# A change to a kernel

A Trainium2 kernel in raw Bass. Each change is traced through the code before it is run; then its result is given, and at the end why.

## The inputs

From the reference program:

~~~python
kernel_name = 'mk_seq_postln_d2_jaxref_r4_7f6b8a'
~~~

The reference program's inputs, by name, type and shape:

~~~text
L0_attn_x: float32 [2, 1024, 512]
L0_attn_wq: float32 [512, 512]
L0_attn_wk: float32 [512, 512]
L0_attn_wv: float32 [512, 512]
L0_attn_wo: float32 [512, 512]
L0_attn_lambda_q1: float32 [16]
L0_attn_lambda_k1: float32 [16]
L0_attn_lambda_q2: float32 [16]
L0_attn_lambda_k2: float32 [16]
L0_attn_subln_w: float32 [32]
L0_ffn_gate_w: int32 [2048, 512]
L0_ffn_gate_scale: float32 [2048]
L0_ffn_up_w: int32 [2048, 512]
L0_ffn_up_scale: float32 [2048]
L0_ffn_down_w: int32 [512, 2048]
L0_ffn_down_scale: float32 [512]
L1_attn_Wq: float32 [512, 512]
L1_attn_Wk: float32 [128, 512]
L1_attn_Wv: float32 [128, 512]
L1_attn_Wo: float32 [512, 512]
L1_attn_lambda_q1: float32 [16]
L1_attn_lambda_k1: float32 [16]
L1_attn_lambda_q2: float32 [16]
L1_attn_lambda_k2: float32 [16]
L1_attn_ln_w: float32 [32]
L1_ffn_weight: float32 [512, 512]
L1_ffn_scale_weight: float32 [512]
L1_ffn_bias: float32 [512]
~~~

## The kernel

This version passes the check below. Parts that the changes do not touch are left out, as marked.

~~~python
import math
from contextlib import ExitStack
import concourse.bass as bass
from concourse import mybir
F32 = mybir.dt.float32
BF16 = mybir.dt.bfloat16
I32 = mybir.dt.int32
F32R = mybir.dt.float32r
ALU = mybir.AluOpType
ACT = mybir.ActivationFunctionType
AX = mybir.AxisListType
ds = bass.ds
P = 128
B, T, D = 2, 1024, 512
TOK = B * T
KD = D // P
CH = 512
NCH = TOK // CH
NT = TOK // P
HD = 16
VD = 2 * HD
NH = D // VD
KV_HEADS = 4
PARTS = 2
# ... lines 25 to 28 left out
SROWS = len(Q_PART) * HD
FROWS = SROWS + 2
HALF = P // 2
STACK_LOADS = 2 * (len(Q_PART) + len(K_PART))
KT = T // P
QC = T // CH
QPC = CH // P
HEADS = B * NH
SBUF_ALIGN = 32
GT = 2
GROUPS = FT // GT
GROUP_BUFFERS = 2
H_SIZE = GROUP_BUFFERS * GT * CH
WRITTEN_OUT = 6
GW = KD * GT * P
EPS = 1e-5
LAMBDA_INIT = 0.8 - 0.6 * math.exp(-0.3 * 12)
# ... lines 46 to 56 stand in the diff
class Layer:
    def __init__(self, name, k_dims, v_dims, causal, pattern, first_pairs, copied_after):
        self.name, self.k_dims, self.v_dims, self.causal = name, k_dims, v_dims, causal
        self.k_heads = 2 if k_dims == D else 1
        self.q_tiles, self.k_tiles = D // P, k_dims // P
        self.units = NCH * (self.q_tiles + self.k_tiles)
        tiles = list(range(self.q_tiles + self.k_tiles))
        early = [0, self.q_tiles] + [m for m in tiles if m not in (0, self.q_tiles)]
        self.tile = [(c, m) for c in range(NCH) for m in (early if c else tiles)]
        self.steps = [(qc, kt, max(0, kt - QPC * qc) * P if causal else 0)
                      for qc in range(QC) for kt in range(QPC * (qc + 1) if causal else KT)]
        self.pairs = []
        for qt in range(KT):
            keys = (qt + 1) * P if causal else T
            for kc in range(-(-keys // CH)):
                self.pairs.append((qt, kc, min(CH, keys - kc * CH), causal and kc == qt // QPC))
        self.masking = [u for u, x in enumerate(self.pairs) if x[3]]
        self.qc_last = [max(s for s, x in enumerate(self.steps) if x[0] == qc) for qc in range(QC)]
        self.pattern, self.first_pairs, self.copied_after = pattern, first_pairs, copied_after
        self.items = self.projections() + self.heads()
# ... lines 77 to 93 stand in the diff
            out.append(item)
            if shift_at == i:
                out.append(("shift", 0))
            while i >= start and at * (len(work) - start) < self.first_pairs * (i + 1 - start):
                out.append(("pair", *divmod(at, len(self.pairs))))
                at += 1
                if at == len(self.pairs):
                    shift_at = i + 1
# ... lines 102 to 129 stand in the diff
    def masked_before(self, n, u):
        at = self.masking.index(u)
        return (n, self.masking[at - 1]) if at else (n - 1, self.masking[-1])
    def v_column(self, n):
        tile = (n // NH) * KT
        col = (n % NH) * VD if self.v_dims == D else ((n % NH) // (NH // KV_HEADS)) * VD
# ... lines 136 to 144 stand in the diff
        self.offset = -(-nc.sbuf_base // SBUF_ALIGN) * SBUF_ALIGN
        self.whole = ctx.enter_context(nc.sbuf_tensor(name, [P, size], F32))
    def taken_by(self, user, shape, dtype, at=0):
        return self.nc.alloc_sbuf_tensor_at(f"{self.name}_{user}", shape, dtype, offset=self.offset + 4 * at)
class Split:
    def __init__(self, hi, lo):
        self.hi, self.lo = hi, lo
    def __getitem__(self, at):
        return Split(self.hi[at], self.lo[at])
def product(pe, out, terms, start=True, stop=True):
    passes = [x for lhs, rhs in terms for x in ((lhs.hi, rhs.hi), (lhs.hi, rhs.lo), (lhs.lo, rhs.hi))]
    for i, (lhs, rhs) in enumerate(passes):
        last = pe.matmul(out, lhs, rhs, start=start and i == 0, stop=stop and i == len(passes) - 1)
    return last
def wait_from_first(engine, semaphore, count):
    if not isinstance(count, int) or count > 0:
        engine.wait_ge(semaphore, count)
def attention_phase(nc, L, xT, q_parts_d, k_parts_d, v_sb, attn_area, w_first, neg_lambda, C, early_q, early_k, loads, w_d=None,
                    x_stage=None, xT_d=None):
    S, U, KH, MT = len(L.steps), len(L.pairs), L.k_heads, L.q_tiles + L.k_tiles
    PAIRS = HEADS // 2
    widths = [D, L.k_dims, L.v_dims]
    first_load = xT_d is not None
    attn = attn_area.whole
    with ExitStack() as ctx:
        sb = lambda n, s, d: ctx.enter_context(nc.sbuf_tensor(f"{L.name}_{n}", s, d))
        ps = lambda n, s, d: ctx.enter_context(nc.psum_tensor(f"{L.name}_{n}", s, d))
        sem = lambda n: ctx.enter_context(nc.semaphore(f"{L.name}_{n}"))
        w_at = [KD * sum(widths[:i]) for i in range(3)]
        staged = [attn_area.whole[:, w_first + at:w_first + at + KD * x].rearrange("p (k n) -> p k n", k=KD)
                  for at, x in zip(w_at, widths)]
        w_area = Area(ctx, nc, f"{L.name}_w_hi", max(KD * sum(widths), PRING * 2 * CH + CH + 2 * QPC * VD))
        w = [Split(w_area.taken_by(f"w{n}", [P, KD, x], F32R, at),
                   attn_area.taken_by(f"{L.name}_w{n}_lo", [P, KD, x], F32R, w_first + at))
             for n, at, x in zip("qkv", w_at, widths)]
        part = [[sb(f"part{r}{i}", [P, CH], F32R) for i in range(PARTS)] for r in range(PART_BUFFERS)]
        q = [early_q] + [xT.hi[:, 2 * (i % 2):2 * (i % 2) + 2, (i // 2) * T:(i // 2 + 1) * T] for i in range(PAIR_RING)]
# ... lines 182 to 188 stand in the diff
        shift = sb("shift", [P, 2 * KT], F32)
        shift_rows = [sb(f"shift_rows{i}", [2 * KT, P], F32R) for i in range(2)]
# ... lines 191 to 201 stand in the diff
            w_in, x_in = [None, sem("w_in1"), sem("w_in2")], [None] + [sem(f"x_in{c}") for c in range(1, NCH)]
            pool_hi, pool_lo = sem("pool_hi"), sem("pool_lo")
        split_hi, split_lo = sem("split_hi"), sem("split_lo")
        qk_done, v_done, v_kept = sem("qk_done"), sem("v_done"), sem("v_kept")
        part_hi, part_lo = sem("part_hi"), sem("part_lo")
        stored = [sem(f"stored{r}") for r in range(PART_BUFFERS)]
        q_in = [sem(f"q_in{i}") for i in range(PAIR_RING + 1)]
        shift_in = sem("shift_in")
        ready = sem("ready")
        scored, exped, masked, summed, out_copied = (sem("scored"), sem("exped"), sem("masked"), sem("summed"),
                                                     sem("out_copied"))
        filled, freed = sem("filled"), sem("freed")
        shift_made, shift_copied = sem("shift_made"), sem("shift_copied")
        out_recip, out_kept = sem("out_recip"), sem("out_kept")
# ... lines 216 to 218 left out
        if first_load:
            jobs += [(x_stage[:, i, 0:CH], xT[:, i, 0:CH], None) for i in range(KD)]
# ... lines 221 to 223 left out
        def slot(p):
            return 1 + (p - 1) % PAIR_RING if p else 0
        def pair_loaded(p):
            uses = (p - 1) // PAIR_RING + 1 if p else 1
            return 16 * (2 * KH + STACK_LOADS * uses)
        def diagonal(s):
            qc, kt, _ = L.steps[s]
            return L.causal and kt >= QPC * qc
        def selected(n, s):
            return n * sum(diagonal(i) for i in range(S)) + sum(diagonal(i) for i in range(s + 1))
        @block.sync
        def _(sp):
            def load(p):
                i = slot(p)
                if p == 0:
# ... lines 239 to 245 stand in the diff
                for sub in range(2):
                    for at in range(len(Q_PART)):
                        rows = slice(HALF * sub + at * HD, HALF * sub + (at + 1) * HD)
                        kept = slice(Q_PART[at] * HD, (Q_PART[at] + 1) * HD)
                        first = 4 * p + sub
                        sp.dma_start(q[i][rows, :, :].bitcast(F32), q_parts_d[first:first + 3:2, kept, :].rearrange("s r t -> r s t")
                                     ).then_inc(q_in[i], 16)
                        kept = slice(K_PART[at] * HD, (K_PART[at] + 1) * HD)
                        heads = slice(first, first + 3, 2) if KH == 2 else slice(p, p + 1)
                        sp.dma_start(k[i][rows, :, :].bitcast(F32), k_parts_d[heads, kept, :].rearrange("s r t -> r s t")
                                     ).then_inc(q_in[i], 16)
                    if p <= PAIR_RING:
                        for h in range(KH):
                            sp.dma_start(k[i][HALF * sub + SROWS:HALF * sub + FROWS, h, :].bitcast(F32),
                                         ones_rows[:, :].bitcast(F32)).then_inc(q_in[i], 16)
            def shift_row(n):
                sp.wait_ge(shift_copied, 2 * (n + 1))
                for sub in range(2):
                    for i in range(2):
                        row = HALF * sub + SROWS + i
                        sp.dma_start(q[slot(n // 2)][row:row + 1, n % 2, :].bitcast(F32),
                                     shift_rows[i][sub * KT:(sub + 1) * KT, :].bitcast(F32)).then_inc(shift_in, 16)
            def load_w(i):
                sp.dma_start(staged[i], w_d[i].rearrange("(k p) n -> p k n", p=P)).then_inc(w_in[i], 16)
            def load_x(c):
                cols = slice(c * CH, (c + 1) * CH)
                sp.dma_start(x_stage[:, :, cols], xT_d.rearrange("(k p) n -> p k n", p=P)[:, :, cols]
                             ).then_inc(x_in[c], 16)
            def store(u):
                c, m = L.tile[u]
                dst, mm, dims = (q_parts_d, m, D) if m < L.q_tiles else (k_parts_d, m - L.q_tiles, L.k_dims)
                first = (c // QC) * (dims // HD) + mm * (P // HD)
                sp.wait_ge(part_lo, u + 1)
                for i in range(PARTS):
                    sp.dma_start(dst[first:first + P // HD, i * HD:(i + 1) * HD, (c % QC) * CH:(c % QC + 1) * CH],
                                 part[u % PART_BUFFERS][i][:, :].bitcast(F32)).then_inc(stored[u % PART_BUFFERS], 16)
            def wait_stored(units):
                for r in range(PART_BUFFERS):
                    sp.wait_ge(stored[r], 16 * PARTS * len(range(r, units, PART_BUFFERS)))
# ... lines 285 to 289 left out
            for what, *at in L.items:
                if what == "unit":
# ... lines 292 to 296 left out
                elif what == "values" and at[0] in (NT // B - 1, NT // B + QPC - 1):
                    load(1 + at[0] // (NT // B))
                elif what == "score":
# ... lines 300 to 302 left out
            wait_stored(L.units)
            load(3)
            load(4)
            for n in range(1, HEADS):
                shift_row(n)
                if n >= 4 and n % 2 == 0 and n // 2 - 1 + PAIR_RING < PAIRS:
                    load(n // 2 - 1 + PAIR_RING)
            sp.wait_ge(shift_in, 64 * HEADS)
        @block.gpsimd
        def _(pool):
            pool.memset(ones_rows[:, :].bitcast(F32), 1.0).then_inc(ready, 1)
            if L.causal:
                pool.memset(mask[:, :], 0.0).then_inc(mask_made, 1)
                pool.wait_ge(mask_made, 1)
                pool.affine_select(out=mask[:, CH - P:CH], in_=mask[:, CH - P:CH], compare_op=ALU.is_ge, fill=MASKED,
                                   base=0, pattern=[[-1, P]], channel_multiplier=1).then_inc(mask_made, 1)
            if first_load:
                for c in range(1, NCH):
                    pool.wait_ge(x_in[c], 16)
                    for i in range(KD):
                        at = (slice(None), i, slice(c * CH, (c + 1) * CH))
                        pool.tensor_copy(xT.hi[at], x_stage[at]).then_inc(pool_hi, 1)
                        pool.wait_ge(pool_hi, (c - 1) * KD + i + 1)
                        pool.tensor_tensor(xT.lo[at], x_stage[at], xT.hi[at], ALU.subtract).then_inc(pool_lo, 1)
            for n in range(HEADS):
                for s in range(S):
# ... lines 329 to 335 stand in the diff
                    pool.wait_ge(summed, 2 * S)
                    for dst, src in loads:
                        pool.dma_start(dst, src).then_inc(loaded, 16)
# ... lines 339 to 381 stand in the diff
                first, final = kt == 0, s == L.qc_last[qc]
                if step == 0:
                    pe.wait_ge(v_kept, NT)
                if first and n + qc:
                    pe.wait_ge(out_copied, QC * n + qc)
# ... lines 387 to 393 stand in the diff
                    for i, lhs in enumerate((v, ones[:, :])):
                        r0 = (2 * sub + i) * VD
                        summing = pe.matmul(p_out[r0:r0 + VD, off:CH], lhs, prob[step % PRING][:, sub, off:CH],
                                            start=first, stop=final)
# ... lines 398 to 408 stand in the diff
                    pe.wait_ge(split_lo, qk_jobs)
                if first_load and c and m == 0:
# ... lines 411 to 428 stand in the diff
                if what == "unit":
                    unit(*at)
                elif what == "values":
# ... lines 432 to 437 stand in the diff
                    sum_up(*at)
                elif what == "turn":
                    turn(*at)
                else:
                    turn_shift(*at)
        @block.scalar
        def _(act):
            def copy_out(n, qc):
                act.wait_ge(summed, n * S + L.qc_last[qc] + 1)
                if n + qc:
# ... lines 448 to 460 stand in the diff
                    act.wait_ge(came, 16)
                act.activation(to.hi, src, ACT.Copy).then_inc(split_hi, 1)
            for what, *at in L.items:
                if what == "unit":
                    u = at[0]
# ... lines 466 to 509 stand in the diff
            def copy_shift(n):
                turned = p_ring[0:2 * KT, L.bank_at["shift", n] % RING, 0:P]
                dve.wait_ge(filled, L.filled_at["shift", n])
                if n:
                    dve.wait_ge(shift_in, 64 * n)
                dve.tensor_copy(shift_rows[0][:, :], turned).then_inc(shift_copied, 1)
                dve.wait_ge(shift_copied, 2 * n + 1)
                dve.tensor_tensor(shift_rows[1][:, :], turned, shift_rows[0][:, :], ALU.subtract
                                  ).then_inc(shift_copied, 1)
                dve.wait_ge(shift_copied, 2 * (n + 1))
                dve.sem_inc(freed, 1)
            def keep(n, qc):
                kept, bank = QC * n + qc, L.bank_at["turn", n, qc]
                dve.wait_ge(filled, L.filled_at["turn", n, qc])
# ... lines 524 to 541 stand in the diff
            dve.wait_ge(ready, 3)
            for i, (src, to, _) in enumerate(jobs):
                dve.wait_ge(split_hi, i + 1)
                dve.tensor_tensor(to.lo, src, to.hi, ALU.subtract).then_inc(split_lo, 1)
            for what, *at in L.items:
# ... lines 547 to 557 stand in the diff
                elif what == "turn":
                    keep(*at)
def tile_pipeline(engine, *stages, written_out=WRITTEN_OUT):
    def step(i, par, live=lambda t: True):
        for lag, f in stages:
            if live(i - lag):
                f(i - lag, (par - lag) % 2)
    for i in range(written_out):
        step(i, i % 2, lambda t: t >= 0)
    if written_out < NT:
        with engine.Fori(0, (NT - written_out) // 2, 1) as j:
            for par in range(2):
                step(2 * j + (written_out + par), par)
    for i in range(NT, NT + max(lag for lag, _ in stages)):
        step(i, i % 2, lambda t: t < NT)
def mix_phase(nc, name, attn, wo_area, norm_w, x, xT, C, loads, convert=None):
    with ExitStack() as ctx:
        sb = lambda n, s, d: ctx.enter_context(nc.sbuf_tensor(f"{name}_{n}", s, d))
        ps = lambda n, s, d: ctx.enter_context(nc.psum_tensor(f"{name}_{n}", s, d))
        sem = lambda n: ctx.enter_context(nc.semaphore(f"{name}_{n}"))
        wo_stage = wo_area.whole[:, :].rearrange("p (k n) -> p k n", k=KD)
        wo = Split(sb("wo_hi", [P, KD, D], F32R), wo_area.taken_by(f"{name}_wo_lo", [P, KD, D], F32R))
        square = sb("square", [P, D], F32)
# ... lines 581 to 583 left out
        normed = [sb(f"normed{i}", [P, D], F32) for i in range(2)]
# ... lines 585 to 590 left out
        p_nT = ps("p_nT", [P, 2, KD, P], F32)
        p_o = ps("p_o", [P, 2, D], F32)
        p_yT = ps("p_yT", [P, 2, KD, P], F32)
# ... lines 594 to 611 left out
        def _(dve):
            def invert(t, par):
                dve.wait_ge(rooted, t + 1)
                wait_from_first(dve, scaled, t)
                dve.reciprocal(inv_rms[:, :], rms[:, :]).then_inc(inverted, 1)
                dve.wait_ge(inverted, t + 1)
                wait_from_first(dve, turned, t - 1)
                dve.tensor_tensor(normed[par][:, :].rearrange("p (h w) -> p h w", w=VD),
                                  attn[:, ds(t * D, D)].rearrange("p (h w) -> p h w", w=VD),
                                  inv_rms[:, :].unsqueeze(2).to_broadcast([P, NH, VD]), ALU.mult).then_inc(scaled, 1)
            def scalars(t, par):
                dve.wait_ge(std_done, t + 1)
                wait_from_first(dve, y_done, t)
                dve.reciprocal(rstd[:, :], std[:, :]).then_inc(rstd_done, 1)
                dve.wait_ge(rstd_done, t + 1)
                dve.scalar_tensor_tensor(out=offset[:, :], in0=mv[:, 0:1], scalar=-1.0, in1=rstd[:, :],
                                         op0=ALU.mult, op1=ALU.mult).then_inc(offset_done, 1)
# ... lines 629 to 637 left out
            def mean_squares(t, par):
                dve.wait_ge(squared, t + 1)
                wait_from_first(dve, rooted, t)
                dve.tensor_reduce(mean_sq[:, :], square[:, :].rearrange("p (h w) -> p h w", w=VD), AX.X,
# ... lines 642 to 652 left out
            for k in range(KD):
                dve.tensor_scalar(wo_stage[:, k, :], wo_stage[:, k, :], norm_w, 1.0 - LAMBDA_INIT, ALU.mult,
                                  ALU.mult).then_inc(wo_scaled, 1)
# ... lines 656 to 661 left out
        def _(act):
            def root(t, par):
                act.wait_ge(summed, t + 1)
                wait_from_first(act, inverted, t)
                act.activation(rms[:, :], mean_sq[:, :], ACT.Sqrt, bias=C.eps[:, 0:1], scale=1.0 / VD
# ... lines 667 to 671 left out
            def turned_value(t, par):
                act.wait_ge(turned, t + 1)
                wait_from_first(act, projected, t - 1)
                act.activation(normed_T[par].hi[:, :, :], p_nT[:, par, :, :], ACT.Copy).then_inc(turned_hi, 1)
            def squares(t, par):
                wait_from_first(act, summed, t)
                act.activation(square[:, :], attn[:, ds(t * D, D)], ACT.Square).then_inc(squared, 1)
# ... lines 679 to 682 left out
            def y_value(t, par):
                act.wait_ge(y_turned, t + 1)
                act.activation(xT.hi[:, :, ds(t * P, P)], p_yT[:, par, :, :], ACT.Copy).then_inc(y_hi, 1)
            for k in range(KD):
                act.wait_ge(wo_scaled, k + 1)
                act.activation(wo.hi[:, k, :], wo_stage[:, k, :], ACT.Copy).then_inc(wo_hi, 1)
# ... lines 689 to 691 left out
        def _(pe):
            def turn(t, par):
                pe.wait_ge(scaled, t + 1)
                wait_from_first(pe, turned_lo, t - 1)
                for i in range(KD):
                    last = pe.transpose(p_nT[:, par, i, :], normed[par][:, i * P:(i + 1) * P], C.ident[:, :])
                last.then_inc(turned, 1)
            def project(t, par):
                pe.wait_ge(turned_lo, t + 1)
                wait_from_first(pe, added, t - 1)
                product(pe, p_o[:, par, :], [(normed_T[par][:, i, :], wo[:, i, :]) for i in range(KD)]
                        ).then_inc(projected, 1)
            def turn_y(t, par):
                pe.wait_ge(y_done, t + 1)
                wait_from_first(pe, y_lo, t - 1)
                for i in range(KD):
                    last = pe.transpose(p_yT[:, par, i, :], x[:, t, i * P:(i + 1) * P], C.ident[:, :])
                last.then_inc(y_turned, 1)
            pe.wait_ge(wo_lo, KD)
            tile_pipeline(pe, (3, project), (5, turn_y), (1, turn), written_out=NT)
def convert_weights(pool, area, done=None):
    for i in range(3):
        piece = area.whole[:, i * GW:(i + 1) * GW]
        converted = pool.tensor_scalar(piece, piece.bitcast(I32), 1.0, -ZERO_POINT, ALU.mult, ALU.add)
        if done is not None:
            converted.then_inc(done, 1)
# ... lines 718 to 722 left out
def ffn_phase(nc, weights, areas, d_scale, room, scales, x, xT, C, loads):
    name = "ffn"
    with ExitStack() as ctx:
        sb = lambda n, s, d: ctx.enter_context(nc.sbuf_tensor(f"{name}_{n}", s, d))
        ps = lambda n, s, d: ctx.enter_context(nc.psum_tensor(f"{name}_{n}", s, d))
        sem = lambda n: ctx.enter_context(nc.semaphore(f"{name}_{n}"))
        w = [Split(sb(f"w{i}_hi", [P, 3 * GW], F32R), area.taken_by("lo", [P, 3 * GW], F32R))
             for i, area in enumerate(areas)]
        stage = [area.whole[:, :].bitcast(I32) for area in areas]
        real = [area.whole[:, :] for area in areas]
        cut = lambda i, part, **sizes: Split(*(a[:, part * GW:(part + 1) * GW].rearrange("p (k n) -> p k n", **sizes)
                                               for a in (w[i].hi, w[i].lo)))
        wg, wu, wd = ([cut(i, part, k=k) for i in range(2)] for part, k in ((0, KD), (1, KD), (2, GT)))
        h_shape = [P, GROUP_BUFFERS, GT, CH]
        h = Split(room.taken_by("h_hi", h_shape, F32R), room.taken_by("h_lo", h_shape, F32R, H_SIZE))
        h_full = [sb(f"h{i}", [P, CH], F32) for i in range(2)]
        silu = [sb(f"silu{i}", [P, CH], F32) for i in range(2)]
# ... lines 740 to 743 left out
        p_g = ps("p_g", [P, 2, CH], F32)
        p_u = ps("p_u", [P, 2, CH], F32)
        p_d = ps("p_d", [P, QPC, D], F32)
# ... lines 747 to 763 left out
        def _(sp):
            def load(g, par):
                wait_from_first(sp, d_done, (g - 1) * (NCH * QPC))
                for dst, src in ffn_group_loads(stage[par], weights, g):
                    sp.dma_start(dst, src).then_inc(w_in, 16)
            for dst, src in loads:
                sp.dma_start(dst, src).then_inc(loaded, 16)
            load(1, 1)
            with sp.Fori(0, GROUPS // 2 - 1, 1) as j:
                for par in range(2):
                    load(2 * j + 2 + par, par)
            sp.wait_ge(loaded, 16 * len(loads))
            sp.wait_ge(w_in, 16 * 3 * (GROUPS - 1))
# ... lines 777 to 782 left out
        def _(pe):
            def gate_up(n, c, par):
                for i in range(GT):
                    m = n * GT + i
                    at = slice(c * CH, (c + 1) * CH)
                    wait_from_first(pe, silu_done, m - 1)
                    product(pe, p_g[:, i % 2, :], [(wg[par][:, k, i * P:(i + 1) * P], xT[:, k, at]) for k in range(KD)]
                            ).then_inc(g_done, 1)
                    wait_from_first(pe, h_done, m - 1)
                    product(pe, p_u[:, i % 2, :], [(wu[par][:, k, i * P:(i + 1) * P], xT[:, k, at]) for k in range(KD)]
                            ).then_inc(u_done, 1)
            def down(n, c, par, banks):
                pe.wait_ge(h_lo, GT * n + GT)
                for t in range(QPC):
                    wait_from_first(pe, added, n * QPC + t + 1 - banks)
                    product(pe, p_d[:, t % banks, :],
                            [(h[:, c % 2, i, t * P:(t + 1) * P], wd[par][:, i, :]) for i in range(GT)]
                            ).then_inc(d_done, 1)
            def turn(c):
                for t in range(QPC):
# ... lines 803 to 805 left out
                    for i in range(KD):
                        last = pe.transpose(p_yT[:, t % 2, i, :], x[:, u, i * P:(i + 1) * P], C.ident[:, :])
                    last.then_inc(y_turned, 1)
            def group(g, par):
                pe.wait_ge(w_lo, 3 * g + 3)
                for c in range(NCH):
# ... lines 812 to 816 left out
                    if isinstance(g, int) and g and c >= 2:
                        turn(c - 2)
            over_groups(pe, group)
            down(GROUPS * NCH - 1, NCH - 1, 1, 2)
            turn(NCH - 2)
            turn(NCH - 1)
        @block.scalar
        def _(act):
            def gate_up(g, c, par):
                n = g * NCH + c
                for i in range(GT):
# ... lines 828 to 836 left out
                    act.activation(h.hi[:, c % 2, i, :], h_full[i % 2][:, :], ACT.Copy).then_inc(h_hi, 1)
            def prepare(g, par, i):
# ... lines 839 to 842 left out
                piece = slice(i * GW, (i + 1) * GW)
                act.activation(w[par].hi[:, piece], real[par][:, piece], ACT.Copy).then_inc(w_hi, 1)
# ... lines 845 to 853 left out
            def y_value(c):
                for t in range(QPC):
                    u = c * QPC + t
                    act.wait_ge(y_turned, u + 1)
                    act.activation(xT.hi[:, :, u * P:(u + 1) * P], p_yT[:, t % 2, :, :], ACT.Copy).then_inc(y_hi, 1)
# ... lines 859 to 877 left out
        def _(dve):
            def gate_up(g, c, par):
                n = g * NCH + c
                for i in range(GT):
# ... lines 882 to 887 left out
                    dve.scalar_tensor_tensor(out=h_full[i % 2][:, :], in0=p_u[:, i % 2, :],
                                             scalar=group_scales[par][:, 1, i:i + 1], in1=silu[i % 2][:, :],
                                             op0=ALU.mult,
                                             op1=ALU.mult).then_inc(h_done, 1)
# ... lines 892 to 894 left out
            def add(n, c, final=False):
# ... lines 896 to 909 left out
                if final:
                    dve.wait_ge(std_done, c + 1)
                    wait_from_first(dve, y_done, c * QPC)
                    dve.reciprocal(rstd[:, :], std[:, :]).then_inc(rstd_done, 1)
                    dve.wait_ge(rstd_done, c + 1)
                    dve.scalar_tensor_tensor(out=offset[:, :], in0=mv[:, :, 0], scalar=-1.0, in1=rstd[:, :],
                                             op0=ALU.mult, op1=ALU.mult).then_inc(offset_done, 1)
            def rest_of_y(c):
                for t in range(QPC):
                    u = c * QPC + t
                    at = slice(u * P, (u + 1) * P)
# ... lines 921 to 923 left out
            def prepare(g, par, i):
# ... lines 925 to 928 left out
                if i == 2:
                    wait_from_first(dve, w_real, 3 * g)
                    for k in range(GT):
                        cols = slice(2 * GW + k * D, 2 * GW + (k + 1) * D)
                        dve.tensor_tensor(real[par][:, cols], real[par][:, cols], d_scale[:, :], ALU.mult
                                          ).then_inc(w_scaled, 1)
                piece = slice(i * GW, (i + 1) * GW)
# ... lines 936 to 938 left out
            def group(g, par):
                last = isinstance(g, int) and g > 0
# ... lines 941 to 956 left out
def linear_phase(nc, w_area, scale, bias, x, xT, out_d, C):
    name = "lin"
    BANKS = 4
    with ExitStack() as ctx:
        sb = lambda n, s, d: ctx.enter_context(nc.sbuf_tensor(f"{name}_{n}", s, d))
        ps = lambda n, s, d: ctx.enter_context(nc.psum_tensor(f"{name}_{n}", s, d))
        sem = lambda n: ctx.enter_context(nc.semaphore(f"{name}_{n}"))
# ... lines 964 to 978 left out
        def _(sp):
            for t in range(NT):
                sp.wait_ge(y_done, t + 1)
                sp.dma_start(out_d[t * P:(t + 1) * P, :], x[:, t, :]).then_inc(stored, 16)
            sp.wait_ge(stored, 16 * NT)
# ... lines 984 to 996 left out
        def _(act):
# ... lines 998 to 1005 left out
            for k in range(KD):
                act.wait_ge(w_scaled, k + 1)
                act.activation(w.hi[:, k, :], w_stage[:, k, :], ACT.Copy).then_inc(w_hi, 1)
            tile_pipeline(act, (1, deviation), (1, normalise))
        @block.vector
        def _(dve):
# ... lines 1012 to 1022 left out
            def scalars(t, par):
                dve.wait_ge(std_done, t + 1)
                wait_from_first(dve, y_done, t)
                dve.reciprocal(rstd[:, :], std[:, :]).then_inc(rstd_done, 1)
                dve.wait_ge(rstd_done, t + 1)
                dve.scalar_tensor_tensor(out=offset[:, :], in0=mv[:, 0:1], scalar=-1.0, in1=rstd[:, :],
                                         op0=ALU.mult, op1=ALU.mult).then_inc(offset_done, 1)
            for k in range(KD):
                dve.tensor_tensor(w_stage[:, k, :], w_stage[:, k, :], scale, ALU.mult).then_inc(w_scaled, 1)
# ... lines 1032 to 1037 left out
def setup_phase(nc, C, lambdas, neg_lambda, norm_ws, norm_w, loads):
    with ExitStack() as ctx:
        sb = lambda n, s, d: ctx.enter_context(nc.sbuf_tensor(f"set_{n}", s, d))
        sem = lambda n: ctx.enter_context(nc.semaphore(f"set_{n}"))
# ... lines 1042 to 1049 left out
        def _(sp):
            for dst, src in loads:
                sp.dma_start(dst, src).then_inc(rest_in, 16)
            for l in range(2):
# ... lines 1054 to 1057 left out
                for i in range(P // VD):
                    sp.dma_start(norm_w[i * VD:(i + 1) * VD, l:l + 1], norm_ws[l].unsqueeze(1)).then_inc(rest_in, 16)
            sp.wait_ge(rest_in, 16 * (len(loads) + 2 * (P // VD)))
# ... lines 1061 to 1068 left out
        def _(dve):
            dve.wait_ge(v_in, 16 * 8)
            dve.tensor_tensor(prod[:, :, :, :], vec[:, :, :, 0, :], vec[:, :, :, 1, :], ALU.mult).then_inc(products, 1)
            dve.wait_ge(products, 1)
            dve.tensor_reduce(dots[:, :, :], prod[:, :, :, :], AX.X, ALU.add).then_inc(products, 1)
# ... lines 1074 to 1078 left out
        def _(act):
            act.wait_ge(products, 2)
            act.activation(lam[:, :, :], dots[:, :, :], ACT.Exp).then_inc(exps, 1)
def program(nc, A, out):
# ... lines 1083 to 1087 left out
    with ExitStack() as ctx:
        sb = lambda n, s, d: ctx.enter_context(nc.sbuf_tensor(n, s, d))
        C = Constants()
        C.ident = sb("ident", [P, P], F32)
        C.eps = sb("eps", [P, 1], F32)
        neg_lambda = [sb(f"neg_lambda{l}", [P, 1], F32) for l in range(2)]
# ... lines 1094 to 1113 left out
        with ExitStack() as layer:
            v_sb = layer.enter_context(nc.sbuf_tensor("v_all0", [P, NT * L0.v_dims], F32))
# ... lines 1116 to 1134 left out
        with ExitStack() as layer:
            v_sb = layer.enter_context(nc.sbuf_tensor("v_all1", [P, NT * L1.v_dims], F32))
# ... lines 1137 to 1173 left out
~~~

## The check

Each version is built for the chip and then run in the instruction-level simulator with its race detector on. The run must end, and the outputs must be finite and agree with the reference within bounds. A version can fail by a data race, a semaphore race, a deadlock, NaN or inf, wrong values, a read of memory that it has not written, or a refusal by the build. The simulator fills memory that was never written with NaN and refuses most reads of bytes that still belong to an earlier tile.

## Change 1, to the kernel above

~~~diff
--- before.py
+++ after.py
@@ -46,11 +46,11 @@
 MASKED = -1e30
 ZERO_POINT = 128.0
 PRING = 4
-RING = 3
+RING = 4
+SCORE_BANKS = 3
+WORK_BANKS = 4
 PAIR_RING = 4
 SUM_LAG = 2
-QK_BANKS = 3
-V_BANKS = 2
 PART_BUFFERS = 3
 EARLY_UNITS = 4
 LOAD_SLOTS = 6
@@ -77,17 +77,24 @@
         later = [x[1] for x in self.items[self.items.index(("shift", 0)):] if x[0] == "unit"]
         self.shift_store = later[1] if len(later) > 1 else None
         self.filled_at, self.bank_at = {}, {}
-        bank = 0
+        bank = fills = 0
         for item in self.items:
-            if item[0] in ("pair", "shift", "turn"):
-                self.bank_at[item] = bank
-                self.filled_at[item] = len(self.bank_at)
-                bank += 2 if item[0] == "pair" else 1
+            if item[0] == "pair":
+                self.bank_at["maxima", *item[1:], 0], self.bank_at["maxima", *item[1:], 1] = bank, bank + 1
+                fills += 1
+                self.filled_at["maxima", *item[1:], 0] = self.filled_at["maxima", *item[1:], 1] = fills
+                bank += 2
+            elif item[0] in ("maxima", "shift", "turn"):
+                fills += 1
+                self.bank_at[item], self.filled_at[item] = bank, fills
+                bank += 1
     def projections(self):
         MT = self.q_tiles + self.k_tiles
         work = []
         for c in range(NCH):
             work += [("unit", c * MT + m) for m in range(MT)] + [("values", c * QPC + t) for t in range(QPC)]
+        self.work_at = {x: i % WORK_BANKS for i, x in enumerate(work)}
+        self.work_ahead = {x: work[i - WORK_BANKS] if i >= WORK_BANKS else None for i, x in enumerate(work)}
         out, at, shift_at = [], 0, None
         start = MT + QPC + EARLY_UNITS - 1 + LOAD_SLOTS
         for i, item in enumerate(work):
@@ -102,28 +109,30 @@
         return out
     def heads(self):
         S, U = len(self.steps), len(self.pairs)
-        out, scores, sums, pairs, shifts = [], 0, 0, self.first_pairs, 1
-        turns = []
-        while scores < SUM_LAG:
-            out.append(("score", *divmod(scores, S)))
-            scores += 1
+        done = {"score": [SUM_LAG] * 2, "maxima": [self.first_pairs] * 2, "sum": 0, "shift": 1}
+        out, turns = [("score", *divmod(i, S), sub) for i in range(SUM_LAG) for sub in range(2)], []
+        def take(name, size, sub):
+            at = done[name][sub]
+            done[name][sub] += 1
+            if at < HEADS * size:
+                out.append((name, *divmod(at, size), sub))
         for _ in range(HEADS):
             for what in self.pattern:
-                if what == "S" and scores < HEADS * S:
-                    out.append(("score", *divmod(scores, S)))
-                    scores += 1
-                elif what == "P" and pairs < HEADS * U:
-                    out.append(("pair", *divmod(pairs, U)))
-                    pairs += 1
-                elif what == "X" and shifts < HEADS:
-                    out.append(("shift", shifts))
-                    shifts += 1
+                if what in "SUV":
+                    for sub in {"S": (0, 1), "U": (0,), "V": (1,)}[what]:
+                        take("score", S, sub)
+                elif what in "PQR":
+                    for sub in {"P": (0, 1), "Q": (0,), "R": (1,)}[what]:
+                        take("maxima", U, sub)
+                elif what == "X" and done["shift"] < HEADS:
+                    out.append(("shift", done["shift"]))
+                    done["shift"] += 1
                 elif what == "T" and turns:
                     out.append(("turn", *turns.pop(0)))
                 elif what == "W":
-                    n, s = divmod(sums, S)
+                    n, s = divmod(done["sum"], S)
                     out.append(("sum", n, s))
-                    sums += 1
+                    done["sum"] += 1
                     if s in self.qc_last:
                         turns.append((n, self.qc_last.index(s)))
         return out + [("turn", *t) for t in turns]
@@ -136,9 +145,10 @@
         return tile, col
     def k_head(self, n):
         return n % 2 if self.k_heads == 2 else 0
-L0 = Layer("l0", D, D, False, "STWSPWSPWSPWPSWPSSWPSWPWSPSWPWPSXWSPWPSSTWPWPWPSWSP",
-           24, (2, 1))
-L1 = Layer("l1", D // 4, D // 4, True, "SPWWPSSWPSTWSPSWWPSXSPWPWPWPSSWPPSWWPST", 20, (2, 1))
+L0 = Layer("l0", D, D, False, "SQRWTURSQRWWVUQVQRWWQRQUVURWQRVUQVWURQVURWXVURQWWQVQRSWUVURQRWVUQVPWWUVQRURWWTV",
+           24, (5, 3))
+L1 = Layer("l1", D // 4, D // 4, True, "QQRSWRSQRUVQWRSUQRWWTSQVWXTRSUPWWRPSQVWWRQUVPSQURWWWV",
+           20, (5, 3))
 class Area:
     def __init__(self, ctx, nc, name, size):
         self.nc, self.name = nc, name
@@ -182,7 +192,7 @@
         k = [early_k] + [xT.lo[:, 2 * (i % 2):2 * (i % 2) + KH, (i // 2) * T:(i // 2 + 1) * T] for i in range(PAIR_RING)]
         prob = [w_area.taken_by(f"prob{i}", [P, 2, CH], F32, i * 2 * CH) for i in range(PRING)]
         sums = w_area.taken_by("sums", [P, CH], F32, PRING * 2 * CH)
-        half = w_area.taken_by("half", [P, 2, QPC, VD], F32, PRING * 2 * CH + CH)
+        half = w_area.taken_by("half", [P, QPC, 2, VD], F32, PRING * 2 * CH + CH)
         ones_rows = attn_area.taken_by(f"{L.name}_ones_rows", [2, T], F32R, NT * D - T)
         ones = sb("ones", [P, VD], F32)
         maxima = sb("maxima", [P, 2, 2 * KT, 2], F32)
@@ -191,11 +201,9 @@
         if L.causal:
             masked_scores = [sb(f"masked_scores{i}", [P, CH], BF16) for i in range(2)]
             mask, mask_made = sb("mask", [P, CH], F32), sem("mask_made")
-        recip = sb("recip", [P, QPC, 2], F32)
-        p_work = ps("p_work", [P, QK_BANKS + V_BANKS, CH], F32)
-        p_qk, p_v = p_work[:, 0:QK_BANKS, :], p_work[:, QK_BANKS:QK_BANKS + V_BANKS, :]
-        p_score = p_work[:, 0:4, :].rearrange("p (i s) c -> p i s c", s=2)
-        p_out = p_work[:, 4, :]
+        recip = sb("recip", [P, QPC, 2, 1], F32)
+        p_work = ps("p_work", [P, WORK_BANKS, CH], F32)
+        p_score, p_out = p_work[:, 0:SCORE_BANKS, :], p_work[:, SCORE_BANKS, :]
         p_ring = ps("p_ring", [P, RING, CH], F32)
         w_in = x_in = 3 * [None]
         if first_load:
@@ -239,7 +247,7 @@
                     wait_stored(MT + 2)
                     sp.wait_ge(ready, 3)
                 elif p > PAIR_RING:
-                    sp.wait_ge(scored, (p - PAIR_RING + 1) * 2 * S)
+                    sp.wait_ge(scored, (p - PAIR_RING + 1) * 4 * S)
                 else:
                     wait_stored(QC * MT)
                     sp.wait_ge(v_done, NT // B * ((i - 1) // 2 + 1))
@@ -329,7 +337,7 @@
                     if diagonal(s):
                         off = L.steps[s][2]
                         part = prob[(n * S + s) % PRING][:, :, off:off + P]
-                        pool.wait_ge(exped, n * S + s + 1)
+                        pool.wait_ge(exped, 2 * (n * S + s + 1))
                         pool.affine_select(out=part, in_=part, compare_op=ALU.is_ge, fill=0.0, base=0,
                                            pattern=[[0, 2], [1, P]], channel_multiplier=-1).then_inc(masked, 1)
                 if n == 1:
@@ -339,43 +347,38 @@
             pool.wait_ge(loaded, 16 * len(loads))
         @block.tensor
         def _(pe):
-            def take_banks(item, count):
-                last = L.bank_at[item] + count - 1
-                if last >= RING:
-                    pe.wait_ge(freed, last - RING + 1)
-            def pair(n, u):
+            def take_bank(item):
+                if L.bank_at[item] >= RING:
+                    pe.wait_ge(freed, L.bank_at[item] - RING + 1)
+            def pair(n, u, subs=(0, 1)):
                 qt, kc, keys, _ = L.pairs[u]
                 i = slot(n // 2)
                 if u == 0:
                     pe.wait_ge(q_in[i], pair_loaded(n // 2))
-                take_banks(("pair", n, u), 2)
-                for sub in range(2):
+                for sub in subs:
+                    take_bank(("maxima", n, u, max(subs)))
                     rows = slice(HALF * sub, HALF * sub + SROWS)
-                    filling = pe.matmul(p_ring[:, (L.bank_at["pair", n, u] + sub) % RING, 0:keys],
+                    filling = pe.matmul(p_ring[:, L.bank_at["maxima", n, u, sub] % RING, 0:keys],
                                         q[i][rows, n % 2, qt * P:(qt + 1) * P],
                                         k[i][rows, L.k_head(n), kc * CH:kc * CH + keys], start=True, stop=True)
                 filling.then_inc(filled, 1)
             def turn_shift(n):
                 pe.wait_ge(shift_made, n + 1)
-                take_banks(("shift", n), 1)
+                take_bank(("shift", n))
                 pe.matmul(p_ring[0:2 * KT, L.bank_at["shift", n] % RING, 0:P], shift[:, :], C.ident[:, :], start=True,
                           stop=True).then_inc(filled, 1)
-            def score(n, s):
+            def score(n, s, sub):
                 qc, kt, off = L.steps[s]
-                i, step = slot(n // 2), n * S + s
-                if step < 2:
-                    pe.wait_ge(part_lo, L.units)
-                    pe.wait_ge(v_kept, NT - 1 + step)
-                if s == 0:
+                i, at = slot(n // 2), 2 * (n * S + s) + sub
+                if at < SCORE_BANKS:
+                    pe.wait_ge(v_kept, NT - WORK_BANKS + 1 + at)
+                else:
+                    pe.wait_ge(exped, at - SCORE_BANKS + 1)
+                if s == 0 and sub == 0:
                     pe.wait_ge(shift_in, 64 * (n + 1))
-                if step >= 2:
-                    pe.wait_ge(exped, step - 1)
-                for sub in range(2):
-                    rows = slice(HALF * sub, HALF * sub + FROWS)
-                    scoring = pe.matmul(p_score[:, step % 2, sub, off:CH],
-                                        k[i][rows, L.k_head(n), kt * P:(kt + 1) * P],
-                                        q[i][rows, n % 2, qc * CH + off:(qc + 1) * CH], start=True, stop=True)
-                scoring.then_inc(scored, 1)
+                rows = slice(HALF * sub, HALF * sub + FROWS)
+                pe.matmul(p_score[:, at % SCORE_BANKS, off:CH], k[i][rows, L.k_head(n), kt * P:(kt + 1) * P],
+                          q[i][rows, n % 2, qc * CH + off:(qc + 1) * CH], start=True, stop=True).then_inc(scored, 1)
             def sum_up(n, s):
                 qc, kt, off = L.steps[s]
                 step = n * S + s
@@ -387,7 +390,7 @@
                 if diagonal(s):
                     pe.wait_ge(masked, selected(n, s))
                 else:
-                    pe.wait_ge(exped, step + 1)
+                    pe.wait_ge(exped, 2 * (step + 1))
                 tile, col = L.v_column(n)
                 v = v_sb[:, (tile + kt) * L.v_dims + col:(tile + kt) * L.v_dims + col + VD]
                 for sub in range(2):
@@ -398,11 +401,17 @@
                 summing.then_inc(summed, 1)
             def turn(n, qc):
                 pe.wait_ge(out_copied, QC * n + qc + 1)
-                take_banks(("turn", n, qc), 1)
+                take_bank(("turn", n, qc))
                 for i in range(QPC):
                     turning = pe.transpose(p_ring[:, L.bank_at["turn", n, qc] % RING, i * P:(i + 1) * P],
                                            sums[:, i * P:(i + 1) * P], C.ident[:, :])
                 turning.then_inc(filled, 1)
+            def wait_work_bank(*item):
+                ahead = L.work_ahead[item]
+                if ahead and ahead[0] == "unit":
+                    pe.wait_ge(part_lo, ahead[1] + 1)
+                elif ahead:
+                    pe.wait_ge(v_kept, ahead[1] + 1)
             def unit(u):
                 c, m = L.tile[u]
                 if u == 0:
@@ -411,18 +420,16 @@
                     pe.wait_ge(pool_lo, KD * c)
                 if u == L.q_tiles:
                     pe.wait_ge(split_lo, qk_jobs + KD)
-                if u >= QK_BANKS:
-                    pe.wait_ge(part_lo, u + 1 - QK_BANKS)
+                wait_work_bank("unit", u)
                 lhs, mm = (w[0], m) if m < L.q_tiles else (w[1], m - L.q_tiles)
-                product(pe, p_qk[:, u % QK_BANKS, :],
+                product(pe, p_work[:, L.work_at["unit", u], :],
                         [(lhs[:, i, mm * P:(mm + 1) * P], xT[:, i, c * CH:(c + 1) * CH]) for i in range(KD)]
                         ).then_inc(qk_done, 1)
             def values(t):
                 if t == 0:
                     pe.wait_ge(split_lo, qk_jobs + 2 * KD)
-                if t >= V_BANKS:
-                    pe.wait_ge(v_kept, t + 1 - V_BANKS)
-                product(pe, p_v[:, t % V_BANKS, 0:L.v_dims],
+                wait_work_bank("values", t)
+                product(pe, p_work[:, L.work_at["values", t], 0:L.v_dims],
                         [(xT[:, i, t * P:(t + 1) * P], w[2][:, i, :]) for i in range(KD)]).then_inc(v_done, 1)
             pe.wait_ge(ready, 3)
             for what, *at in L.items:
@@ -432,6 +439,8 @@
                     values(*at)
                 elif what == "pair":
                     pair(*at)
+                elif what == "maxima":
+                    pair(*at[:2], at[2:])
                 elif what == "score":
                     score(*at)
                 elif what == "sum":
@@ -448,13 +457,14 @@
                     before = ("turn", n, qc - 1) if qc else ("turn", n - 1, QC - 1)
                     act.wait_ge(filled, L.filled_at[before])
                 act.activation(sums[:, :], p_out[:, :], ACT.Copy).then_inc(out_copied, 1)
-            def exp(n, s):
+            def exp(n, s, sub):
                 qc, kt, off = L.steps[s]
                 step = n * S + s
-                act.wait_ge(scored, step + 1)
+                at = 2 * step + sub
+                act.wait_ge(scored, at + 1)
                 if step >= PRING:
                     act.wait_ge(summed, step - PRING + 1)
-                act.activation(prob[step % PRING][:, :, off:CH], p_score[:, step % 2, :, off:CH], ACT.Exp,
+                act.activation(prob[step % PRING][:, sub, off:CH], p_score[:, at % SCORE_BANKS, off:CH], ACT.Exp,
                                scale=HD ** -0.5).then_inc(exped, 1)
             for i, (src, to, came) in enumerate(jobs):
                 if came:
@@ -466,44 +476,44 @@
                     act.wait_ge(qk_done, u + 1)
                     if u >= PART_BUFFERS:
                         act.wait_ge(stored[u % PART_BUFFERS], 16 * PARTS * (u // PART_BUFFERS))
-                    act.activation(part[u % PART_BUFFERS][0][:, :], p_qk[:, u % QK_BANKS, :], ACT.Copy
+                    act.activation(part[u % PART_BUFFERS][0][:, :], p_work[:, L.work_at["unit", u], :], ACT.Copy
                                    ).then_inc(part_hi, 1)
                 elif what == "values":
                     t = at[0]
                     act.wait_ge(v_done, t + 1)
-                    act.activation(v_sb[:, t * L.v_dims:(t + 1) * L.v_dims], p_v[:, t % V_BANKS, 0:L.v_dims], ACT.Copy
+                    act.activation(v_sb[:, t * L.v_dims:(t + 1) * L.v_dims], p_work[:, L.work_at["values", t], 0:L.v_dims], ACT.Copy
                                    ).then_inc(v_kept, 1)
             copies = {}
             for n in range(HEADS):
                 for qc, s in enumerate(L.qc_last):
-                    copies.setdefault(min(n * S + s + L.copied_after[qc], HEADS * S - 1), []).append((n, qc))
-            for step in range(HEADS * S):
-                exp(*divmod(step, S))
-                for at in copies.get(step, []):
-                    copy_out(*at)
+                    at = 2 * (n * S + s) + 1 + L.copied_after[qc]
+                    copies.setdefault(min(at, 2 * HEADS * S - 1), []).append((n, qc))
+            for at in range(2 * HEADS * S):
+                exp(*divmod(at // 2, S), at % 2)
+                for done in copies.get(at, []):
+                    copy_out(*done)
         @block.vector
         def _(dve):
-            def reduce(n, u):
+            def reduce(n, u, subs=(0, 1)):
                 qt, kc, keys, masking = L.pairs[u]
-                bank = L.bank_at["pair", n, u]
                 if u == 0 and n >= 2:
                     dve.wait_ge(shift_made, n - 1)
-                dve.wait_ge(filled, L.filled_at["pair", n, u])
-                for sub in range(2):
+                for sub in subs:
+                    dve.wait_ge(filled, L.filled_at["maxima", n, u, sub])
                     to = maxima[:, n % 2, sub * KT + qt, kc:kc + 1]
-                    scores = p_ring[:, (bank + sub) % RING, 0:keys]
+                    scores = p_ring[:, L.bank_at["maxima", n, u, sub] % RING, 0:keys]
                     if masking:
                         if (n, u, sub) == (0, L.masking[0], 0):
                             dve.wait_ge(mask_made, 2)
                         before = (n, u) > (0, L.masking[0]) and L.masked_before(n, u)
                         if before:
-                            dve.wait_ge(freed, L.bank_at["pair", before[0], before[1]] + sub + 1)
+                            dve.wait_ge(freed, L.bank_at["maxima", before[0], before[1], sub] + 1)
                         dve.tensor_tensor_reduce(masked_scores[sub][:, 0:keys], scores, mask[:, CH - keys:CH], 1.0, MASKED,
                                                  ALU.add, ALU.max, to).then_inc(freed, 1)
                     else:
                         dve.tensor_reduce(to, scores, AX.X, ALU.max).then_inc(freed, 1)
             def make_shift(n):
-                dve.wait_ge(freed, L.bank_at["pair", n, U - 1] + 2)
+                dve.wait_ge(freed, max(L.bank_at["maxima", n, U - 1, sub] for sub in range(2)) + 1)
                 if n:
                     dve.wait_ge(filled, L.filled_at["shift", n - 1])
                 dve.tensor_reduce(shift[:, :], maxima[:, n % 2, :, :], AX.X, ALU.max, negate=True).then_inc(shift_made, 1)
@@ -524,18 +534,16 @@
                 cols = p_ring[:, bank % RING, :].rearrange("p (b s w) -> p b s w", b=QPC, s=2)
                 if kept:
                     dve.wait_ge(out_kept, kept)
-                dve.reciprocal(recip[:, :, :], cols[:, :, :, VD]).then_inc(out_recip, 1)
+                dve.reciprocal(recip[:, :, :, 0], cols[:, :, :, VD]).then_inc(out_recip, 1)
                 dve.wait_ge(out_recip, kept + 1)
-                dve.tensor_tensor(half[:, 0, :, :], cols[:, :, 0, 0:VD], recip[:, :, 0:1].to_broadcast([P, QPC, VD]),
-                                  ALU.mult)
-                dve.tensor_tensor(half[:, 1, :, :], cols[:, :, 1, 0:VD], recip[:, :, 1:2].to_broadcast([P, QPC, VD]),
+                dve.tensor_tensor(half[:, :, :, :], cols[:, :, :, 0:VD], recip[:, :, :, :].to_broadcast([P, QPC, 2, VD]),
                                   ALU.mult).then_inc(freed, 1)
                 dve.wait_ge(freed, bank + 1)
                 tiles = attn[:, :].rearrange("p (t c) -> p t c", c=D)
                 tile = (n // NH) * KT + qc * QPC
                 to = tiles[:, tile:tile + QPC, (n % NH) * VD:(n % NH + 1) * VD]
                 dve.scalar_tensor_tensor(
-                    out=to, in0=half[:, 1, :, :], scalar=neg_lambda, in1=half[:, 0, :, :],
+                    out=to, in0=half[:, :, 1, :], scalar=neg_lambda, in1=half[:, :, 0, :],
                     op0=ALU.mult, op1=ALU.add).then_inc(out_kept, 1)
             dve.memset(ones[:, :], 1.0).then_inc(ready, 1)
             dve.memset(maxima[:, :, :, :], -3e38).then_inc(ready, 1)
@@ -547,11 +555,15 @@
                 if what == "unit":
                     u = at[0]
                     dve.wait_ge(part_hi, u + 1)
-                    dve.tensor_tensor(part[u % PART_BUFFERS][1][:, :], p_qk[:, u % QK_BANKS, :],
+                    dve.tensor_tensor(part[u % PART_BUFFERS][1][:, :], p_work[:, L.work_at["unit", u], :],
                                       part[u % PART_BUFFERS][0][:, :], ALU.subtract).then_inc(part_lo, 1)
                 elif what == "pair":
                     reduce(*at)
                     if at[1] == U - 1:
+                        make_shift(at[0])
+                elif what == "maxima":
+                    reduce(*at[:2], at[2:])
+                    if at[1] == U - 1 and L.bank_at[what, *at] > L.bank_at[what, *at[:2], 1 - at[2]]:
                         make_shift(at[0])
                 elif what == "shift":
                     copy_shift(*at)
~~~

### Trace

1. The hunks, in order.
 - Constants: RING 3 to 4, SCORE_BANKS 3, WORK_BANKS 4; QK_BANKS and V_BANKS removed.
 - Layer: `bank_at`/`filled_at` are keyed per sub under "maxima"; `work_at`/`work_ahead` are added.
 - `heads()`: scores and maxima can be emitted one sub at a time (U, V, Q, R).
 - L0/L1: new patterns; `copied_after` becomes (5, 3).
 - Buffers: `half` and `recip` reshaped; `p_work` has 4 banks, with `p_score` in 0 to 2 and `p_out` in 3.
 - sync: the `scored` threshold is doubled. gpsimd: the `exped` threshold is doubled.
 - PE: `take_bank`, `pair` with subs, one-sub `score`, `sum_up`, `wait_work_bank`, `unit`, `values`.
 - ACT: one-sub `exp`, and `copies` counted in half steps.
 - DVE: `reduce` per sub, `make_shift`, a single product in `keep`.

2. PSUM space: 4 + 4 banks of [P, 512] F32 is 8 banks of 2 KiB, which is all of PSUM and the same total as the old 5 + 3. It fits.

3. Projection banks. L0 has 8 units and 4 values per chunk, so the work list has 48 entries; L1 has 9 per chunk, 36 entries. Entry i uses bank i % 4 and waits for entry i-4. A former unit is closed by `part_lo`: DVE subtracts after `part_hi`, so both ACT and DVE have read the bank. A former value is closed by `v_kept`. The last four entries are values 12 to 15, in banks 0 to 3, for both layers.

4. Can the first scores overwrite values? `at` = 0, 1, 2 wait for `v_kept` 13, 14, 15, the last users of banks 0, 1, 2. Bank 3 (`p_out`) waits for `v_kept` NT = 16. The removed `part_lo` wait is covered, because the units' banks were each taken over by a value that waited. Closed.

5. Ring banks. "pair" assigns two consecutive numbers and one fill; a single "maxima" assigns one of each. DVE walks `L.items` in the same order and adds one to `freed` per bank, so `freed >= bank - 3` frees the occupant four numbers back. In `pair`, `max(subs)` makes a double wait for its later bank. `make_shift` runs at the later of the two last maxima and waits for that bank + 1. Closed.

6. Pattern totals, L0 (S = 16 steps, U = 16 pairs): S 3, U 13, V 13 give 16 scores per sub; P 1, Q 15, R 15 give 16 maxima per sub; W is 16, X 1, T 2. For L1 (12 steps), S 7, U 5, V 5 give 12 per sub. Counts agree.

7. Order of scores. `take` keeps a separate counter per sub, while "S" takes sub 0 and then sub 1. Question: can PE issue scores in an order other than `at` = 2*step + sub? L0 begins "SQRWTURSQRWWVUQV". The prologue emits steps 0 and 1, `at` 0 to 3.
 - First S: (2,0), (2,1), `at` 4, 5.
 - U: (3,0), `at` 6.
 - Second S: `done` is [4, 3], so sub 0 takes step 4, `at` 8, and sub 1 takes step 3, `at` 7.
 - V after "QRWW": (4,1), `at` 9.
 PE therefore issues 4, 5, 6, 8, 7, 9. The remaining L0 letters alternate U and V, so the inversion occurs once per head.

8. What ACT does with that order. ACT's loop is `for at in range(2 * HEADS * S): exp(*divmod(at // 2, S), at % 2)`, strictly 6, 7, 8. Its guard is `act.wait_ge(scored, at + 1)`, which counts matmuls rather than naming one. Each score matmul adds one:
 - `at` 6 makes `scored` 7.
 - `at` 8 makes it 8.
 - `at` 7 makes it 9.
 The Trainium skill's TensorE page states that matmuls start and complete in program order, so the eighth increment is always that of `at` 8. `exp(0, 3, 1)` has `at` 7 and waits for 8, so it is released by the matmul into bank 8 % 3 = 2. It then reads `p_score[:, 7 % 3]`, bank 1, whose matmul is only the ninth increment.

9. Does some other line order them? In `exp`, step 3 is below PRING = 4, so the `summed` wait does not apply. The PE wait for `at` 7 is `exped >= 5`, which only protects the old content (`at` 4) of bank 1; for `at` 8 it is `exped >= 6`. Neither makes ACT follow matmul 7. `copies` puts the first copy-out of L0 at 2*7 + 1 + 5 = 20, after this exp. No edge remains from matmul 7 to exp 7: a TensorE write and a ScalarE read of one bank are unordered. The Trainium skill's PSUM page calls two engines in one bank and quadrant at once a collision that hardware does not arbitrate.

10. Which kind of failure? All `scored` increments come from PE in fixed order, so the wait is always met by the same increment; the semaphore itself is not ambiguous. The memory access is. Stale `at` 4 scores could also be exponentiated, giving wrong values, but the unordered access comes first.

11. L1, from "QQRSWRSQRUVQWRSUQRWWTSQV": after a balanced S, U is followed by S and then V, the same inversion; "SUPWWRPSQV" repeats it. The fault is in both layers.

12. Deadlock: could `copied_after` 5 stall? Sum step 7 is the eighth W, pattern place 42; by then sub 0 has reached step 10, `at` 20, needing `exped` 18. ACT finishes exp 20 and then waits for `summed` 8, which needs `exped` 16. The second copy falls at 31 + 3 = 34, score (17,0), issued at place 74 before the last W. No cycle.

13. The rest. `prob` is read by gpsimd and PE after `exped` 2*(step + 1), both halves written by ACT in order. The sync reload at (p-3)*4S is two scores per step over two heads; in both patterns the two sub counters are equal where a head's last score is taken, so that count is sound. `keep` reads one PSUM tensor and an SBUF broadcast on VectorE, which is legal, and `half`'s size is unchanged.

14. Forecast: the build should go through, and the first inverted score of L0, `at` 7 in head 0, should be reported as an unordered PE write against an ACT read of PSUM bank 1. It is present on every schedule, since no semaphore joins the pair, and it ranks above the possible wrong values that follow from it.

Verdict before the run: it fails with a data race (chance of passing: 4 in 100).

### Result

The version failed with a data race.

~~~text
PsumBankConflict: PSUM bank conflict (core 0): Activation READ(l0_p_work) and the earlier PE WRITE(l0_p_work) both use PSUM bank 1, partitions 0-31, and nothing orders them: the earlier instruction is PE instruction #641 and engine Activation is only synchronized with PE instructions through #640.
Prior Instruction I-1439 :  PE Matmult wait:S[l0_exped]>=5 out=[dt.float32@l0_p_work_set+512:[[2048, 128], [1, 512]]] in=[dt.float32r@x_early_q_111_set+262144:[[4096, 50], [1, 512]], dt.float32r@x_early_k_112_set+262528:[[4096, 50], [1, 128]]] start_tensor_calc=True stop_tensor_calc=True tile_size=(64, 128) tile_position=(64, 0)  update:S[l0_scored]++1
Current Instruction I-8768 : ACT Activation wait:S[l0_scored]>=8 out=[dt.float32@l0_w_hi_prob3_122_set+512:[[1024, 128], [1, 512]]] in=[dt.float32@l0_p_work_set+512:[[2048, 128], [1, 512]], 0, 0.25, 0] func=ActivationFunctionType.Exp  update:S[l0_exped]++1
~~~

## Trying a fix

Steps 7 and 8 found this. PE instruction #641 is the matmul of `at` 7: wait `l0_exped` >= 5, partition 64, bank 1. The Activation waits `l0_scored` >= 8, which only reaches #640, `at` 8. Scores must be issued in `at` order in both layers.

~~~diff
--- before.py
+++ after.py
@@ -120,6 +120,6 @@
             for what in self.pattern:
                 if what in "SUV":
-                    for sub in {"S": (0, 1), "U": (0,), "V": (1,)}[what]:
-                        take("score", S, sub)
+                    for _ in range(2 if what == "S" else 1):
+                        take("score", S, int(done["score"][0] > done["score"][1]))
                 elif what in "PQR":
                     for sub in {"P": (0, 1), "Q": (0,), "R": (1,)}[what]:
~~~

Taking whichever half is behind yields 4, 5, 6, 7, 8, 9, so each `scored` and `exped` count names its own matmul and bank. Every place still emits the same number of scores. Recounting both patterns against the `summed`, `exped`, `out_copied` and shift waits gives no cycle. The remaining risk is a second fault, in the ring banks or `keep`, that the first one hid; it seems small. Chance of passing: 89 in 100.

The patched version passed the check.

The run confirms that scores issued in `at` order pass for both layers and that no hidden fault shows; the patched version was not run on a chip. It is a cure: `scored` now names the matmul whose bank ACT reads. Given up is the choice of sub by the letters U and V, which now both mean "the next half". Maxima need no such mending, since each single one has its own `filled_at`.

## Why change 1 failed

The rule, from the code, is that where each producer raises the counted semaphore itself, as each score matmul here does, a counting wait covers one of them only if its count cannot be reached without that one's increment. The same order on both sides is one way to get that; a wait for 9 would also have covered the matmul of `at` 7, issued eighth or ninth. The earlier kernel issued both subs inside one `score`, with one increment, so PE and ACT both went step by step. A chip could fail too, if the two accesses overlap in time: the Trainium skill's PSUM page says a TensorE write meeting a ScalarE read in one bank and quadrant raises an error, with mostly wrong data (not run).

The trace in hindsight. Step 7 decided it, by running the two sub counters by hand; step 8 turned the order into a wait released by the wrong matmul. Step 7's remark that the remaining L0 letters alternate U and V leaves out the S at place 54; both counters are equal there, so one inversion per head still holds. Step 11's second place, in L1, recounts correctly: U, then S, then V, twice. The patched version removes it with the same lines; the failing run did not reach it. Step 12's deadlock check numbers only L0; the patched version's pass settles L1 for the simulator. Stale scores giving wrong values, in step 10, were not seen in a run.

To carry over. When a change splits one counted step into parts that a pattern can emit separately, run the pattern by hand and check, for each counting wait of the consumer, that the part it guards is always among the increments needed to reach the count. Where the count is the part's own number plus one, this means that the parts must be emitted in the order of their numbers.
